# A change to a kernel

A Trainium2 kernel in raw Bass. Each change is traced through the code before it is run; then its result is given, and at the end why.

## The inputs

The reference program's inputs, by name, type and shape:

~~~text
dense_ctx: float32 [1024, 16]
ids: int32 [1024, 39]
tbl_0: float32 [12500, 16]
tbl_1: float32 [1000, 16]
tbl_2: float32 [1250, 16]
tbl_3: float32 [12500, 16]
tbl_4: float32 [125000, 16]
tbl_5: float32 [1000, 16]
tbl_6: float32 [1000, 16]
tbl_7: float32 [12500, 16]
tbl_8: float32 [1250, 16]
tbl_9: float32 [12500, 16]
tbl_10: float32 [1000, 16]
tbl_11: float32 [12500, 16]
tbl_12: float32 [1250, 16]
tbl_13: float32 [1250, 16]
tbl_14: float32 [1000, 16]
tbl_15: float32 [1000, 16]
tbl_16: float32 [1000, 16]
tbl_17: float32 [1000, 16]
tbl_18: float32 [125000, 16]
tbl_19: float32 [12500, 16]
tbl_20: float32 [125000, 16]
tbl_21: float32 [1000, 16]
tbl_22: float32 [12500, 16]
tbl_23: float32 [12500, 16]
tbl_24: float32 [1250, 16]
tbl_25: float32 [125000, 16]
tbl_26: float32 [12500, 16]
tbl_27: float32 [125000, 16]
tbl_28: float32 [125000, 16]
tbl_29: float32 [12500, 16]
tbl_30: float32 [1250, 16]
tbl_31: float32 [125000, 16]
tbl_32: float32 [1250, 16]
tbl_33: float32 [1250, 16]
tbl_34: float32 [1000, 16]
tbl_35: float32 [1000, 16]
tbl_36: float32 [12500, 16]
tbl_37: float32 [1250, 16]
tbl_38: float32 [1000, 16]
W_top1: float32 [272, 512]
b_top1: float32 [512]
W_top2: float32 [512, 256]
b_top2: float32 [256]
W_top3: float32 [256, 1]
L0_rec_w0: float32 [1521, 128]
L0_rec_b0: float32 [128]
L0_rec_w1: float32 [4992, 128]
L0_rec_b1: float32 [128]
L0_rec_w2: float32 [4992, 128]
L0_rec_b2: float32 [128]
~~~

## The kernel

This version passes the check below. Lines that stand in the diff are not repeated here, as marked.

~~~python
from contextlib import ExitStack
import concourse.bass as bass
from concourse import mybir
FIELDS, DIM, BATCH, MAPS = 39, 16, 1024, 128
PART = 128
TILES_G = 4
GROUPS_B = 4
TILES_B = TILES_G * GROUPS_B
BLOCKS = BATCH // PART
BATCH_T = PART // DIM
GROUP_N = TILES_G * PART
BLOCK_N = PART * DIM
DELTAS = FIELDS // 2 + 1
SHIFTS = 3
ROWS = SHIFTS * FIELDS
PAIR_K = -(-DELTAS // SHIFTS)
# ... lines 17 to 23 stand in the diff
LAG = 2
SLOTS_G = TILES_G * CHUNKS
# ... lines 26 to 32 stand in the diff
    return sum(width(k) for k in range(c + 1) if k not in ACT_CHUNKS)
def act_steps(c):
# ... lines 35 to 42 stand in the diff
    def at(self, per_block, value):
        if isinstance(self.block, int):
            return per_block * self.block + value
        if per_block not in self.bases:
            self.bases[per_block] = self.engine.snap(self.block * per_block)
        return self.bases[per_block] + value
    def wait(self, sem, per_block, value):
        v = self.at(per_block, value)
        if not isinstance(v, int) or v > 0:
            self.engine.wait_ge(sem, v)
def cin_kernel(nc, ids, tables, dense_t, sel, mask, ident, ident_b, w0ab, b0, w1, b1, w2, b2,
               wt1, bt1, wt2, bt2, wt3, out):
    fp32, f32r, bf16 = mybir.dt.float32, mybir.dt.float32r, mybir.dt.bfloat16
    ALU, ACT = mybir.AluOpType, mybir.ActivationFunctionType
    ctx = ExitStack()
    with ctx:
        def sb(name, shape, dt=fp32):
            return ctx.enter_context(nc.sbuf_tensor(name, shape, dt))
        def pb(name, shape, dt=fp32):
            return ctx.enter_context(nc.psum_tensor(name, shape, dt))
        def sem(name):
            return ctx.enter_context(nc.semaphore(name))
        sel_sb = sb("sel_sb", [ROWS, PAIR_K + 1, ROWS], bf16)
# ... lines 66 to 72 stand in the diff
        b0_col = sb("b0_col", [PART, 1])
        b1_row = sb("b1_row", [PART, MAPS])
        b2_col = sb("b2_col", [PART, 1])
        b2_16 = sb("b2_16", [PART, 1])
        wt1_sb = sb("wt1_sb", [PART, 2, HIDDEN1])
        wt1_ctx = sb("wt1_ctx", [DIM, HIDDEN1])
        wt2_sb = sb("wt2_sb", [PART, HIDDEN1 // PART, HIDDEN2])
        wt3_sb = sb("wt3_sb", [PART, HIDDEN2 // PART])
        bt1_col = sb("bt1_col", [PART, HIDDEN1 // PART])
        bt2_col = sb("bt2_col", [PART, HIDDEN2 // PART])
        dense_sb = sb("dense_sb", [DIM, BATCH])
        idx = sb("idx", [PART, FIELDS], mybir.dt.int32)
        emb = sb("emb", [PART, FIELDS * DIM])
        emb_rest = sb("emb_rest", [PART, FIELDS * DIM])
        emb3 = sb("emb3", [PART, ROWS, DIM], bf16)
        x0_parts = sb("x0_parts", [ROWS, BATCH * DIM], bf16)
# ... lines 89 to 94 stand in the diff
        dve_part = sb("dve_part", [PART, 2, 2, MAPS])
        x2_t = sb("x2_t", [PART, TILES_G, MAPS])
        x0_diag = sb("x0_diag", [PART, TILES_G, COLS, BATCH_T])
# ... lines 98 to 108 stand in the diff
        p_ps = pb("p_ps", [PART, 512])
        sh_ps = pb("sh_ps", [PART, 512])
        sh_b = sh_ps[:, :].bitcast(bf16)
        s_const = sem("s_const")
        s_w1 = sem("s_w1")
        s_late = sem("s_late")
        s_idx = sem("s_idx")
        s_emb = sem("s_emb")
# ... lines 117 to 128 stand in the diff
        s_x0t = sem("s_x0t")
        s_sh = sem("s_sh")
# ... lines 131 to 136 stand in the diff
        s_diag = sem("s_diag")
        s_p = sem("s_p")
        s_pe = sem("s_pe")
        s_z1 = sem("s_z1")
        s_top = sem("s_top")
        s_hid = sem("s_hid")
        s_out = sem("s_out")
        def shared_use(n, j):
            if isinstance(n.block, int) and n.block == 0 and j == 0:
                return 0, 3
            return 7, 2 + j
        G4 = GROUPS_B
        T16 = TILES_B
        block = ctx.enter_context(nc.Block())
        @block.sync
        def _(sp):
            sp.dma_start(idx[:, :], ids[0:PART, :]).then_inc(s_idx, 16)
            consts = [(sel_sb[:, :, :], sel), (mask_sb[:, :], mask), (ident_sb[:, :], ident),
                      (identb_sb[:, :], ident_b), (w0_raw, w0ab),
                      (b0_col[:, :], b0.rearrange("(p a) -> p a", a=1)),
                      (b2_col[:, :], b2.rearrange("(p a) -> p a", a=1)),
                      (b1_row[:, :], b1.rearrange("(a s) -> a s", a=1).broadcast_to([PART, MAPS]))]
            for dst, src in consts:
                sp.dma_start(dst, src).then_inc(s_const, 16)
            w1_v = w1.rearrange("(i j) s -> j i s", j=PART)
            sp.dma_start(w1_raw[:, 0:FIELDS * MAPS].rearrange("p (i s) -> p i s", s=MAPS), w1_v).then_inc(s_w1, 16)
            late = [(w2_sb[:, :, :], w2.rearrange("(i j) s -> j i s", j=PART)),
                    (wt1_sb[:, :, :], wt1[0:2 * PART, :].rearrange("(k p) m -> p k m", p=PART)),
                    (wt1_ctx[:, :], wt1[2 * PART:2 * PART + DIM, :]),
                    (wt2_sb[:, :, :], wt2.rearrange("(k p) m -> p k m", p=PART)),
                    (wt3_sb[:, :], wt3),
                    (bt1_col[:, :], bt1),
                    (bt2_col[:, :], bt2),
                    (dense_sb[:, :], dense_t)]
            for dst, src in late:
                sp.dma_start(dst, src).then_inc(s_late, 16)
            def next_indices(b):
                n = Count(sp, b)
                n.wait(s_emb, 16 * FIELDS, 16 * FIELDS)
                row = (b + 1) * PART if isinstance(b, int) else sp.snap((b + 1) * PART)
                sp.dma_start(idx[:, :], ids[bass.ds(row, PART), :]).then_inc(s_idx, 16)
# ... lines 178 to 184 stand in the diff
        def _(pool):
            def gather(f):
                pool.indirect_dma_start(emb[:, f * DIM:(f + 1) * DIM], None, tables[f],
                                        bass.IndirectOffsetOnAxis(ap=idx[:, f:f + 1], axis=0)).then_inc(s_emb, 16)
            def diagonal(n, tile):
                g, t = divmod(tile, TILES_G)
                n.wait(s_x0t, G4, g + 1)
                n.wait(s_p, T16, tile - TILES_G + 1)
                pool.tensor_tensor(x0_diag[:, t, :, :],
                                   x0_t[:, g % 2, t, :].unsqueeze(2).broadcast_to([PART, COLS, BATCH_T]),
# ... lines 195 to 233 stand in the diff
                e3 = emb3[:, :, :].rearrange("p a d -> p (a d)")
                w = FIELDS * DIM
                n.wait(s_emb, 16 * FIELDS, 2 * 16 * FIELDS)
                n.wait(s_sh, 7, 2 if isinstance(n.block, int) and n.block == 0 else 1)
# ... lines 238 to 243 stand in the diff
                act.activation(w1_hi[:, a:e], w1_raw[:, a:e], ACT.Copy).then_inc(s_whi, 1)
            act.wait_ge(s_const, 16 * 8)
            act.activation(b2_16[:, :], b2_col[:, :], ACT.Copy, scale=float(DIM)).then_inc(s_b2, 1)
            def x0_parts_out(n, nxt, half, use):
                n.wait(s_sh, *use)
                start = (n.block + nxt) * BLOCK_N
                if not isinstance(start, int):
                    start = act.snap(start)
                dst = x0_parts[:, bass.ds(start, BLOCK_N)].rearrange("p (b d) -> p d b", d=DIM)
                src = sh_b[0:ROWS, :].rearrange("p (d b) -> p d b", b=PART)
                act.activation(dst[:, 8 * half:8 * half + 8, :], src, ACT.Copy).then_inc(s_shfree, 1)
            def rep_out(n, g):
                n.wait(s_sel, 8 * G4, 8 * g + 1)
                n.wait(s_pair, 7 * G4, 7 * g)
                n.wait(s_x0t, G4, g)
                act.activation(x0_rep[:, :], sel_ps[0:ROWS, :], ACT.Copy).then_inc(s_rep, 1)
# ... lines 260 to 269 stand in the diff
                act.activation(x1_hi[g % 2][:, :], x1_ps[:, :], ACT.Identity, bias=b0_col[:, :]).then_inc(s_xhi, 1)
            def scale_chunk(n, tile, c):
                g, t = divmod(tile, TILES_G)
                n.wait(s_t, CHUNKS * T16, CHUNKS * tile + c + 1)
                if c == ACT_CHUNKS[0]:
                    n.wait(s_x0t, G4, g + 1)
                    n.wait(s_x2, T16, tile - 1)
                for w in range(PER):
                    i = PER * c + w
                    ins = act.activation(act_part[:, tile % 2, PER * ACT_CHUNKS.index(c) + w, :],
                                         t_ps[:, (CHUNKS * tile + c) % BANKS, w * MAPS:(w + 1) * MAPS],
                                         ACT.Copy, scale=x0_t[:, g % 2, t, i:i + 1])
                ins.then_inc(s_act, 1)
            def p_out(n, tile, first_block):
                n.wait(s_p, T16, tile + 1)
                if tile == 0 and not first_block:
                    n.wait(s_sh, *shared_use(n, 1)[:1], shared_use(n, 1)[1] + 1)
                    n.wait(s_z1, 1, 0)
                b = BATCH_T * (tile % TILES_B)
                act.activation(p_sb[:, :, b:b + BATCH_T],
                               p_ps[:, 0:COLS * BATCH_T].rearrange("p (i b) -> p i b", b=BATCH_T),
                               ACT.Copy).then_inc(s_pe, 1)
            def z_out(n, which, done, use=None):
                start = (n.block - 1) * PART
                if not isinstance(start, int):
                    start = act.snap(start)
                if which == 0:
                    n.wait(s_pe, *done)
                    act.activation(z[:, 0, bass.ds(start, PART)], p_sb[:, FIELDS, :], ACT.Copy).then_inc(s_z1, 1)
                else:
# ... lines 300 to 305 stand in the diff
            def body(b, last=False):
                n = Count(act, b)
                first = isinstance(b, int) and b == 0
                for slot in range(TILES_B * CHUNKS):
                    tile, c = divmod(slot, CHUNKS)
                    g, sg = divmod(slot, SLOTS_G)
                    ahead = not (last and g == GROUPS_B - 1)
                    if c in ACT_CHUNKS:
                        scale_chunk(n, tile, c)
                    if sg == 0 and ahead:
# ... lines 316 to 323 stand in the diff
                        z_out(n, 0, (T16, 0))
                    if not first and slot == Z_FIRST + Z_SLOTS - 1:
                        z_out(n, 1, None, filled(n, 1))
                    if not last and slot == PREP_SLOTS[0] - 8:
                        parts(n)
                    if not last and slot in PREP_SLOTS:
                        half = PREP_SLOTS.index(slot)
                        x0_parts_out(n, 1, half, filled(n, 4 + half))
            start = Count(act, 0)
            act.wait_ge(s_emb, 16 * FIELDS)
            e3 = emb3[:, :, :].rearrange("p a d -> p (a d)")
# ... lines 335 to 344 stand in the diff
                body(b)
            body(BLOCKS - 1, last=True)
            end = Count(act, BLOCKS)
            for tile in (-2, -1):
                p_out(end, tile, True)
            z_out(end, 0, (T16, 0))
# ... lines 351 to 372 stand in the diff
                g, t = divmod(tile, TILES_G)
                seq = CHUNKS * tile + c
                if c == 0 and t == 0:
                    n.wait(s_xhi, G4, g + 1)
# ... lines 377 to 383 stand in the diff
                dst = t_ps[:, seq % BANKS, 0:width(c) * MAPS]
                hi, lo = (x[g % 2][:, t * PART:(t + 1) * PART] for x in (x1_hi, x1_lo))
                pe.matmul(dst, hi, w1_hi[:, cols], start=True, stop=False)
                pe.matmul(dst, hi, w1_lo[:, cols], start=False, stop=False)
                pe.matmul(dst, lo, w1_hi[:, cols], start=False, stop=True).then_inc(s_t, 1)
            def select(n, g, k):
                if k == 1:
                    n.wait(s_rep, G4, g + 1)
                else:
                    n.wait(s_pair, 7 * G4, 7 * g + (k - 1 if k else 0))
                if g == GROUPS_B:
                    n.wait(s_shfree, 3, 4)
                start = n.block * BLOCK_N + g * GROUP_N
                if not isinstance(start, int):
                    start = pe.snap(start)
# ... lines 399 to 410 stand in the diff
                                       ident_sb[0:ROWS, 0:ROWS])
                ins.then_inc(s_sh, 1)
            def turn_parts(half):
                for d in range(8):
                    ins = pe.transpose(sh_b[0:ROWS, d * PART:(d + 1) * PART], emb3[:, :, 8 * half + d],
                                       identb_sb[:, :])
                ins.then_inc(s_sh, 1)
            def products(n, tile):
                n.wait(s_x2, T16, tile + 1)
                n.wait(s_diag, T16, tile + 1)
                n.wait(s_pe, T16, tile)
                t = tile % TILES_G
                pe.matmul(p_ps[:, 0:COLS * BATCH_T], x2_t[:, t, :],
                          x0_diag[:, t, :, :].rearrange("p i b -> p (i b)"), start=True, stop=True).then_inc(s_p, 1)
            def layer2(fields):
                for i in fields:
                    ins = pe.matmul(sh_ps[:, 0:PART], w2_sb[:, i, :], p_sb[:, i, :], start=(i == 0),
                                    stop=(i == FIELDS - 1))
                if i == FIELDS - 1:
                    ins.then_inc(s_sh, 1)
            def bank_free(n, x0t, other):
                n.wait(s_x0t, G4, x0t)
                n.wait(s_shfree, 3, other)
            def body(b, last=False):
                n = Count(pe, b)
                first = isinstance(b, int) and b == 0
                for slot in range(TILES_B * CHUNKS):
                    tile, c = divmod(slot, CHUNKS)
                    g, sg = divmod(slot, SLOTS_G)
                    ahead = not (last and g == GROUPS_B - 1)
                    chunk(n, tile, c)
                    if ahead:
                        if sg == 0:
# ... lines 444 to 450 stand in the diff
                            if sg == sel_slot(k):
                                select(n, g + 1, k + 1)
                    if c == 2 and not (first and tile < LAG):
                        products(n, tile - LAG)
                    if not first and Z_FIRST <= slot < Z_FIRST + Z_SLOTS:
                        if slot == Z_FIRST:
                            n.wait(s_pe, T16, 0)
                            bank_free(n, 2, 1)
                        k = Z_PER * (slot - Z_FIRST)
                        layer2(range(k, min(k + Z_PER, FIELDS)))
                    if not last and slot in PREP_SLOTS:
                        half = PREP_SLOTS.index(slot)
                        n.wait(s_part, 2, 4)
# ... lines 464 to 469 stand in the diff
            pe.wait_ge(s_rest, 2)
            for half in range(2):
                if half:
                    pe.wait_ge(s_shfree, 1)
# ... lines 474 to 481 stand in the diff
            pe.wait_ge(s_wlo, CHUNKS)
            body(0)
            pe.wait_ge(s_late, 16 * 8)
            with pe.Fori(1, BLOCKS - 1) as b:
                body(b)
            body(BLOCKS - 1, last=True)
            end = Count(pe, BLOCKS)
            for tile in (-2, -1):
                products(end, tile)
            end.wait(s_pe, T16, 0)
            pe.wait_ge(s_shfree, 3 * (BLOCKS - 1) + 2)
            pe.wait_ge(s_x0t, G4 * BLOCKS)
# ... lines 494 to 529 stand in the diff
                dve.scalar_tensor_tensor(out=x1_lo[g % 2][:, :], in0=x1_ps[:, :], scalar=b0_col[:, :],
                                         in1=x1_hi[g % 2][:, :].bitcast(fp32), op0=ALU.add,
                                         op1=ALU.subtract).then_inc(s_xlo, 1)
            def rest(n, nxt):
                e3 = emb3[:, :, :].rearrange("p a d -> p (a d)")
                w = FIELDS * DIM
                n.wait(s_part, 2, 2 * nxt + 1)
                dve.tensor_tensor(emb_rest[:, :], emb[:, :], e3[:, 0:w], ALU.subtract).then_inc(s_rest, 1)
                n.wait(s_part, 2, 2 * nxt + 2)
                n.wait(s_rest, 2, 2 * nxt + 1)
                dve.tensor_tensor(e3[:, 2 * w:3 * w], emb_rest[:, :], e3[:, w:2 * w], ALU.subtract).then_inc(s_rest, 1)
# ... lines 541 to 549 stand in the diff
                    src = t_ps[:, (CHUNKS * tile + c) % BANKS, w * MAPS:(w + 1) * MAPS]
                    x0 = x0_t[:, g % 2, t, PER * c + w:PER * c + w + 1]
                    if step == 0:
# ... lines 553 to 584 stand in the diff
                dve.tensor_tensor(w1_lo[:, a:e], w1_raw[:, a:e], w1_hi[:, a:e].bitcast(fp32),
                                  ALU.subtract).then_inc(s_wlo, 1)
            start = Count(dve, 0)
# ... lines 588 to 598 stand in the diff
    import concourse.bacc as bacc
    from concourse.bass_utils import run_bass_kernel_spmd
    nc = bacc.Bacc("TRN2", target_bir_lowering=False, num_devices=1)
    arrays = {}
    def dram(name, a):
        a = np.ascontiguousarray(a)
        arrays[name] = a
        return nc.dram_tensor(name, a.shape, mybir.dt.from_np(a.dtype), kind="ExternalInput").ap()
    field = np.arange(FIELDS)
    sel = np.zeros((3, FIELDS, PAIR_K + 1, SHIFTS, FIELDS), ml_dtypes.bfloat16)
    for r in range(SHIFTS):
        sel[:, field, 0, r, field] = 1
    first, second = [], []
    for delta in range(DELTAS):
        k, r = divmod(delta, SHIFTS)
        sel[:, (field + delta) % FIELDS, 1 + k, r, field] = 1
        first.append(field)
        second.append((field + delta) % FIELDS)
    mask = np.repeat(np.eye(BATCH_T, dtype=np.float32), DIM, axis=0)
    w0 = np.asarray(inputs["L0_rec_w0"]).reshape(FIELDS, FIELDS, MAPS)
    i, j = np.stack(first), np.stack(second)
    w0ab = np.zeros((2, PAIR_K * SHIFTS, FIELDS, MAPS), np.float32)
    w0ab[0, :DELTAS] = w0[i, j]
    w0ab[1, 1:DELTAS] = w0[j[1:], i[1:]]
    w0ab = w0ab.reshape(2, PAIR_K, ROWS, MAPS).transpose(2, 0, 1, 3).reshape(ROWS, 2, PAIR_K * MAPS)
    args = [dram("ids", np.asarray(inputs["ids"])),
            [dram(f"tbl_{f}", np.asarray(inputs[f"tbl_{f}"])) for f in range(FIELDS)],
            dram("dense_t", np.asarray(inputs["dense_ctx"]).T),
            dram("sel", sel.reshape(ROWS, PAIR_K + 1, ROWS)), dram("mask", mask),
            dram("ident", np.eye(PART, dtype=np.float32)),
            dram("ident_b", np.eye(PART).astype(ml_dtypes.bfloat16)), dram("w0ab", w0ab)]
    for name in ("L0_rec_b0", "L0_rec_w1", "L0_rec_b1", "L0_rec_w2", "L0_rec_b2", "W_top1", "b_top1", "W_top2",
                 "b_top2", "W_top3"):
        a = np.asarray(inputs[name])
        if name in ("b_top1", "b_top2", "W_top3"):
            a = a.reshape(-1, PART).T
        args.append(dram(name, a))
    out = nc.dram_tensor("out_0", (BATCH, 1), mybir.dt.float32, kind="ExternalOutput").ap()
    cin_kernel(nc, *args, out)
    r = run_bass_kernel_spmd(nc, [arrays], core_ids=[0])
    return r.results[0]["out_0"]
~~~

## The check

Each version is built for the chip and then run in the instruction-level simulator with its race detector on. The run must end, and the outputs must be finite and agree with the reference within bounds. A version can fail by a data race, a semaphore race, a deadlock, NaN or inf, wrong values, a read of memory that it has not written, or a refusal by the build. The simulator fills memory that was never written with NaN and refuses most reads of bytes that still belong to an earlier tile.

## Change 1, to the kernel above

~~~diff
--- before.py
+++ after.py
@@ -17,7 +17,9 @@
 PER = 4
 CHUNKS = -(-FIELDS // PER)
 BANKS = 4
-ACT_CHUNKS = (1, 4, 7)
+ACT_CHUNKS = (0, 3, 5, 8)
+ACT_C = len(ACT_CHUNKS)
+SUMS = 5
 ACT_FIELDS = PER * len(ACT_CHUNKS)
 DVE_FIELDS = FIELDS - ACT_FIELDS
 COLS = FIELDS + 1
@@ -26,7 +28,12 @@
 HIDDEN1, HIDDEN2 = 512, 256
 Z_FIRST, Z_SLOTS, Z_PER = 17, 8, 5
 PREP_SLOTS = (104, 110)
-GATHERS_T = 4
+GATHERS_T = 3
+EARLY_TILE = 11
+EARLY = GATHERS_T * (TILES_B - EARLY_TILE)
+TOP_SLOT = 121
+TOP_PIECES = ((0, 256), (256, 512), (512, 768), (768, 896), (896, 1024))
+TOP_STEPS = HIDDEN1 // PART + HIDDEN2 // PART + 1
 def width(c):
     return min(PER, FIELDS - PER * c)
 def dve_steps(c):
@@ -35,8 +42,17 @@
     return sum(1 for k in range(c + 1) if k in ACT_CHUNKS)
 def sel_slot(k):
     return 4 + 4 * k
+def high_slot(k):
+    return 6 + 4 * k
+def low_slot(k):
+    return 7 + 4 * k
 def mm_slot(k):
-    return 9 + 4 * k
+    return 11 + 4 * k
+def top_steps(slot):
+    span, steps = TILES_B * CHUNKS - 1 - TOP_SLOT, (len(TOP_PIECES) - 1) * TOP_STEPS
+    def before(at):
+        return min(steps, max(0, at - TOP_SLOT) * steps // span)
+    return range(before(slot), before(slot + 1))
 class Count:
     def __init__(self, engine, block):
         self.engine, self.block, self.bases = engine, block, {}
@@ -66,7 +82,8 @@
         mask_sb = sb("mask_sb", [PART, BATCH_T])
         ident_sb = sb("ident_sb", [PART, PART])
         identb_sb = sb("identb_sb", [PART, PART], bf16)
-        w0_sb = sb("w0_sb", [ROWS, PAIR_K, MAPS])
+        w0_hi = sb("w0_hi", [ROWS, PAIR_K * MAPS], f32r)
+        w0_lo = sb("w0_lo", [ROWS, PAIR_K * MAPS], f32r)
         w1_hi = sb("w1_hi", [PART, FIELDS * MAPS], f32r)
         w1_lo = sb("w1_lo", [PART, FIELDS * MAPS], f32r)
         w2_sb = sb("w2_sb", [PART, FIELDS, MAPS])
@@ -89,6 +106,8 @@
         x0_rep = sb("x0_rep", [ROWS, GROUP_N])
         x0_t = sb("x0_t", [PART, 2, TILES_G, COLS])
         pair = sb("pair", [ROWS, 2, GROUP_N])
+        pair_hi = sb("pair_hi", [ROWS, 2, GROUP_N], f32r)
+        pair_lo = sb("pair_lo", [ROWS, 2, GROUP_N], f32r)
         x1_hi = [sb(f"x1_hi{g}", [PART, GROUP_N], f32r) for g in range(2)]
         x1_lo = [sb(f"x1_lo{g}", [PART, GROUP_N], f32r) for g in range(2)]
         act_part = sb("act_part", [PART, 2, ACT_FIELDS, MAPS])
@@ -98,11 +117,12 @@
         p_sb = sb("p_sb", [PART, COLS, PART])
         z = sb("z", [PART, 2, BATCH])
         y_sb = sb("y_sb", [1, BATCH])
+        hid1 = sb("hid1", [PART, HIDDEN1 // PART, 256])
         w1_raw = p_sb[:, :, :].rearrange("p a b -> p (a b)")
         w0_raw = act_part[0:ROWS, :, :, :].rearrange("p a b c -> p (a b c)")[:, 0:2 * PAIR_K * MAPS] \
             .rearrange("p (a k) -> p a k", a=2)
-        hid1 = p_sb[:, 0:4 * HIDDEN1 // PART, :].rearrange("p a b -> p (a b)").rearrange("p (m n) -> p m n", m=4)
-        hid2 = p_sb[:, 16:24, :].rearrange("p a b -> p (a b)").rearrange("p (m n) -> p m n", m=2)
+        hid2 = emb[:, 0:512].rearrange("p (m n) -> p m n", m=2)
+        w0_sum = pair[:, :, :].rearrange("p a n -> p (a n)")[:, 0:PAIR_K * MAPS]
         t_ps = pb("t_ps", [PART, BANKS, 512])
         sel_ps = pb("sel_ps", [PART, 512])
         x1_ps = pb("x1_ps", [PART, 512])
@@ -117,12 +137,16 @@
         s_set = sem("s_set")
         s_whi = sem("s_whi")
         s_wlo = sem("s_wlo")
+        s_w0hi = sem("s_w0hi")
+        s_w0lo = sem("s_w0lo")
         s_b2 = sem("s_b2")
         s_part = sem("s_part")
         s_rest = sem("s_rest")
         s_sel = sem("s_sel")
         s_rep = sem("s_rep")
         s_pair = sem("s_pair")
+        s_phi = sem("s_phi")
+        s_plo = sem("s_plo")
         s_mm0 = sem("s_mm0")
         s_xhi = sem("s_xhi")
         s_xlo = sem("s_xlo")
@@ -131,6 +155,7 @@
         s_shfree = sem("s_shfree")
         s_t = sem("s_t")
         s_acc = sem("s_acc")
+        s_join = sem("s_join")
         s_act = sem("s_act")
         s_sum = sem("s_sum")
         s_x2 = sem("s_x2")
@@ -178,7 +203,7 @@
             next_indices(0)
             with sp.Fori(1, BLOCKS - 1) as b:
                 next_indices(b)
-            sp.wait_ge(s_hid, 2 * (6 + 1))
+            sp.wait_ge(s_hid, TOP_STEPS * len(TOP_PIECES))
             sp.dma_start(out.rearrange("n a -> a n"), y_sb[:, :]).then_inc(s_out, 16)
             sp.wait_ge(s_out, 16)
         @block.gpsimd
@@ -195,39 +220,51 @@
                                    mask_sb[:, :].unsqueeze(1).broadcast_to([PART, COLS, BATCH_T]),
                                    ALU.mult).then_inc(s_diag, 1)
             def sum_parts(n, tile):
-                u, v = act_part[:, tile % 2, :, :], dve_part[:, tile % 2, :, :]
-                n.wait(s_act, 3 * T16, 3 * tile + 2)
-                pool.tensor_tensor(u[:, 0:4, :], u[:, 0:4, :], u[:, 4:8, :], ALU.add).then_inc(s_sum, 1)
-                n.wait(s_act, 3 * T16, 3 * tile + 3)
-                n.wait(s_sum, 4 * T16, 4 * tile + 1)
-                pool.tensor_tensor(u[:, 0:4, :], u[:, 0:4, :], u[:, 8:12, :], ALU.add).then_inc(s_sum, 1)
-                n.wait(s_sum, 4 * T16, 4 * tile + 2)
-                pool.tensor_tensor(u[:, 0:2, :], u[:, 0:2, :], u[:, 2:4, :], ALU.add).then_inc(s_sum, 1)
-                n.wait(s_acc, DVE_FIELDS * T16, DVE_FIELDS * (tile + 1))
-                n.wait(s_sum, 4 * T16, 4 * tile + 3)
-                pool.tensor_tensor(u[:, 0:2, :], u[:, 0:2, :], v, ALU.add).then_inc(s_sum, 1)
-                n.wait(s_sum, 4 * T16, 4 * tile + 4)
+                u = act_part[:, tile % 2, :, :]
+                def add(step, to, of, count):
+                    if step:
+                        n.wait(s_sum, SUMS * T16, SUMS * tile + step)
+                    pool.tensor_tensor(u[:, to:to + count, :], u[:, to:to + count, :], u[:, of:of + count, :],
+                                       ALU.add).then_inc(s_sum, 1)
+                n.wait(s_act, ACT_C * T16, ACT_C * tile + 3)
+                add(0, 4, 8, 4)
+                n.wait(s_act, ACT_C * T16, ACT_C * tile + 4)
+                add(1, 4, 12, 4)
+                add(2, 4, 6, 2)
+                add(3, 2, 4, 2)
+                n.wait(s_join, T16, tile + 1)
+                add(4, 0, 2, 2)
+                n.wait(s_sum, SUMS * T16, SUMS * (tile + 1))
                 n.wait(s_p, T16, tile - TILES_G + 1)
                 pool.tensor_tensor(x2_t[:, tile % TILES_G, :], u[:, 0, :], u[:, 1, :], ALU.add).then_inc(s_x2, 1)
-            def body(b, last=False):
+            def body(b, rest=True, early=True):
                 n = Count(pool, b)
                 for tile in range(TILES_B):
-                    if not last and tile == 0:
-                        n.wait(s_idx, 16, 32)
-                        n.wait(s_rest, 2, 2)
+                    starts = early and tile == EARLY_TILE
+                    if starts:
+                        n.wait(s_idx, 16, 48)
+                        n.wait(s_rest, 2, 4)
                     diagonal(n, tile)
-                    if not last:
-                        for f in range(GATHERS_T * tile, min(GATHERS_T * (tile + 1), FIELDS)):
+                    if rest and tile < EARLY_TILE:
+                        for f in range(EARLY + GATHERS_T * tile, min(EARLY + GATHERS_T * (tile + 1), FIELDS)):
+                            gather(f)
+                    if early and tile >= EARLY_TILE:
+                        for f in range(GATHERS_T * (tile - EARLY_TILE), GATHERS_T * (tile - EARLY_TILE + 1)):
                             gather(f)
                     sum_parts(n, tile)
             pool.wait_ge(s_idx, 16)
             for f in range(FIELDS):
                 gather(f)
+            pool.wait_ge(s_idx, 32)
+            pool.wait_ge(s_rest, 2)
+            for f in range(EARLY):
+                gather(f)
             pool.wait_ge(s_const, 16 * 8)
             body(0)
-            with pool.Fori(1, BLOCKS - 1) as b:
+            with pool.Fori(1, BLOCKS - 2) as b:
                 body(b)
-            body(BLOCKS - 1, last=True)
+            body(BLOCKS - 2, early=False)
+            body(BLOCKS - 1, rest=False, early=False)
         @block.scalar
         def _(act):
             def parts(n):
@@ -238,6 +275,8 @@
                 act.activation(e3[:, 0:w], emb[:, :], ACT.Copy).then_inc(s_part, 1)
                 n.wait(s_rest, 2, 3)
                 act.activation(e3[:, w:2 * w], emb_rest[:, :], ACT.Copy).then_inc(s_part, 1)
+            act.wait_ge(s_set, 2)
+            act.activation(w0_hi[:, :], w0_sum, ACT.Copy).then_inc(s_w0hi, 1)
             act.wait_ge(s_w1, 16)
             for c in range(CHUNKS):
                 a, e = c * PER * MAPS, min((c + 1) * PER, FIELDS) * MAPS
@@ -260,10 +299,15 @@
             def x0t_out(n, g, use):
                 n.wait(s_sh, *use)
                 n.wait(s_acc, DVE_FIELDS * T16, DVE_FIELDS * TILES_G * (g - 1))
-                n.wait(s_act, 3 * T16, 3 * TILES_G * (g - 1))
+                n.wait(s_act, ACT_C * T16, ACT_C * TILES_G * (g - 1))
                 n.wait(s_diag, T16, TILES_G * (g - 1))
                 src = sh_ps[:, :].rearrange("p (t r) -> p t r", t=TILES_G)[:, :, 0:FIELDS]
                 act.activation(x0_t[:, g % 2, :, 0:FIELDS], src, ACT.Copy).then_inc(s_x0t, 1)
+            def pair_high(n, g, k):
+                n.wait(s_pair, 7 * G4, 7 * g + k + 1)
+                n.wait(s_mm0, 7 * G4, 7 * g + k - 1)
+                half = (7 * g + k) % 2
+                act.activation(pair_hi[:, half, :], pair[:, half, :], ACT.Copy).then_inc(s_phi, 1)
             def x1_high(n, g):
                 n.wait(s_mm0, 7 * G4, 7 * (g + 1))
                 n.wait(s_t, CHUNKS * T16, CHUNKS * TILES_G * (g - 1))
@@ -300,6 +344,19 @@
                     n.wait(s_sh, *use)
                     act.activation(z[:, 1, bass.ds(start, PART)], sh_ps[:, 0:PART], ACT.Identity,
                                    bias=b2_16[:, :]).then_inc(s_shfree, 1)
+            def top_out(step):
+                piece, m = divmod(step, TOP_STEPS)
+                a, e = TOP_PIECES[piece]
+                src = (sel_ps, x1_ps)[step % 2]
+                act.wait_ge(s_top, step + 1)
+                if m < 4:
+                    ins = act.activation(hid1[:, m, 0:e - a], src[:, 0:e - a], ACT.Relu, bias=bt1_col[:, m:m + 1])
+                elif m < 6:
+                    ins = act.activation(hid2[:, m - 4, 0:e - a], src[:, 0:e - a], ACT.Relu,
+                                         bias=bt2_col[:, m - 4:m - 3])
+                else:
+                    ins = act.activation(y_sb[:, a:e], src[0:1, 0:e - a], ACT.Copy)
+                ins.then_inc(s_hid, 1)
             def filled(n, j):
                 per, value = shared_use(n, j)
                 return per, value + 1
@@ -316,8 +373,14 @@
                         rep_out(n, g + 1)
                     if sg == 5 and ahead:
                         x0t_out(n, g + 1, filled(n, (0, 2, 3, 6)[g]))
+                    for k in range(PAIR_K):
+                        if sg == high_slot(k) and ahead:
+                            pair_high(n, g + 1, k)
                     if sg == mm_slot(PAIR_K - 1) + 1 and ahead:
                         x1_high(n, g + 1)
+                    if last:
+                        for step in top_steps(slot - 1):
+                            top_out(step)
                     if c == 4 and not (first and tile < LAG):
                         p_out(n, tile - LAG, first)
                     if not first and slot == Z_FIRST:
@@ -335,10 +398,13 @@
             act.activation(e3[:, 0:FIELDS * DIM], emb[:, :], ACT.Copy).then_inc(s_part, 1)
             act.wait_ge(s_rest, 1)
             act.activation(e3[:, FIELDS * DIM:2 * FIELDS * DIM], emb_rest[:, :], ACT.Copy).then_inc(s_part, 1)
+            act.wait_ge(s_late, 16 * 8)
             for half in range(2):
                 x0_parts_out(start, 0, half, (0, half + 1))
             rep_out(start, 0)
             x0t_out(start, 0, (0, 3))
+            for k in range(PAIR_K):
+                pair_high(start, 0, k)
             x1_high(start, 0)
             body(0)
             with act.Fori(1, BLOCKS - 1) as b:
@@ -351,22 +417,8 @@
             act.wait_ge(s_sh, 7 * (BLOCKS - 1) + 2 + 4 + 1)
             act.activation(z[:, 1, BATCH - PART:BATCH], sh_ps[:, 0:PART], ACT.Identity,
                            bias=b2_16[:, :]).then_inc(s_shfree, 1)
-            act.wait_ge(s_late, 16 * 8)
-            for half in range(2):
-                base = 7 * half
-                for m in range(4):
-                    act.wait_ge(s_top, base + m + 1)
-                    if m == 0 and half == 1:
-                        act.wait_ge(s_top, 6)
-                    act.activation(hid1[:, m, :], t_ps[:, m, :], ACT.Relu, bias=bt1_col[:, m:m + 1]).then_inc(s_hid, 1)
-                for m in range(2):
-                    act.wait_ge(s_top, base + 4 + m + 1)
-                    if m == 0 and half == 1:
-                        act.wait_ge(s_top, 7)
-                    act.activation(hid2[:, m, :], (sel_ps, x1_ps)[m][:, :], ACT.Relu,
-                                   bias=bt2_col[:, m:m + 1]).then_inc(s_hid, 1)
-                act.wait_ge(s_top, base + 7)
-                act.activation(y_sb[:, 512 * half:512 * half + 512], p_ps[0:1, :], ACT.Copy).then_inc(s_hid, 1)
+            for step in range((len(TOP_PIECES) - 1) * TOP_STEPS, len(TOP_PIECES) * TOP_STEPS):
+                top_out(step)
         @block.tensor
         def _(pe):
             def chunk(n, tile, c):
@@ -377,7 +429,7 @@
                     n.wait(s_xlo, G4, g + 1)
                 back_tile, back_c = divmod(seq - BANKS, CHUNKS)
                 if back_c in ACT_CHUNKS:
-                    n.wait(s_act, 3 * T16, 3 * back_tile + act_steps(back_c))
+                    n.wait(s_act, ACT_C * T16, ACT_C * back_tile + act_steps(back_c))
                 else:
                     n.wait(s_acc, DVE_FIELDS * T16, DVE_FIELDS * back_tile + dve_steps(back_c))
                 cols = slice(c * PER * MAPS, (c * PER + width(c)) * MAPS)
@@ -399,12 +451,17 @@
                 pe.matmul(sel_ps[0:ROWS, :], sel_sb[:, k, :], x0_parts[:, bass.ds(start, GROUP_N)],
                           start=True, stop=True).then_inc(s_sel, 1)
             def layer0(n, g, k):
-                n.wait(s_pair, 7 * G4, 7 * g + k + 1)
+                n.wait(s_phi, 7 * G4, 7 * g + k + 1)
+                n.wait(s_plo, 7 * G4, 7 * g + k + 1)
                 if k == 0:
                     n.wait(s_xlo, G4, g)
-                pe.matmul(x1_ps[:, :], w0_sb[:, k, :], pair[:, (7 * g + k) % 2, :], start=(k == 0),
+                hi, lo = (x[:, k * MAPS:(k + 1) * MAPS] for x in (w0_hi, w0_lo))
+                half = (7 * g + k) % 2
+                pe.matmul(x1_ps[:, :], hi, pair_hi[:, half, :], start=(k == 0), stop=False)
+                pe.matmul(x1_ps[:, :], hi, pair_lo[:, half, :], start=False, stop=False)
+                pe.matmul(x1_ps[:, :], lo, pair_hi[:, half, :], start=False,
                           stop=(k == PAIR_K - 1)).then_inc(s_mm0, 1)
-            def turn_x0(n, g, use, before_x0t):
+            def turn_x0(n, g):
                 n.wait(s_rep, G4, g + 1)
                 for t in range(TILES_G):
                     ins = pe.transpose(sh_ps[:, t * PART:t * PART + ROWS], x0_rep[:, t * PART:(t + 1) * PART],
@@ -444,7 +501,7 @@
                             select(n, g + 1, 0)
                         if sg == 4:
                             bank_free(n, g + 1, (1, 2, 2, 4)[g])
-                            turn_x0(n, g + 1, None, None)
+                            turn_x0(n, g + 1)
                         for k in range(PAIR_K):
                             if sg == mm_slot(k):
                                 layer0(n, g + 1, k)
@@ -464,6 +521,36 @@
                         n.wait(s_rest, 2, 4)
                         bank_free(n, 4, 2 + half)
                         turn_parts(half)
+                    if last:
+                        if slot == TOP_SLOT:
+                            pe.wait_ge(s_pair, 7 * G4 * BLOCKS)
+                            pe.wait_ge(s_xlo, G4 * BLOCKS)
+                            pe.wait_ge(s_z1, BLOCKS - 1)
+                            pe.wait_ge(s_shfree, 3 * (BLOCKS - 1) + 2)
+                        for step in top_steps(slot):
+                            top(step)
+            def top(step):
+                piece, m = divmod(step, TOP_STEPS)
+                a, e = TOP_PIECES[piece]
+                w = e - a
+                dst = (sel_ps, x1_ps)[step % 2]
+                if step >= 2:
+                    pe.wait_ge(s_hid, step - 1)
+                if m < 4:
+                    mc = slice(m * PART, (m + 1) * PART)
+                    pe.matmul(dst[:, 0:w], wt1_sb[:, 0, mc], z[:, 0, a:e], start=True, stop=False)
+                    pe.matmul(dst[:, 0:w], wt1_sb[:, 1, mc], z[:, 1, a:e], start=False, stop=False)
+                    ins = pe.matmul(dst[:, 0:w], wt1_ctx[:, mc], dense_sb[:, a:e], start=False, stop=True)
+                elif m < 6:
+                    mc = slice((m - 4) * PART, (m - 3) * PART)
+                    pe.wait_ge(s_hid, TOP_STEPS * piece + 4)
+                    for k in range(4):
+                        ins = pe.matmul(dst[:, 0:w], wt2_sb[:, k, mc], hid1[:, k, 0:w], start=(k == 0), stop=(k == 3))
+                else:
+                    pe.wait_ge(s_hid, TOP_STEPS * piece + 6)
+                    for k in range(2):
+                        ins = pe.matmul(dst[0:1, 0:w], wt3_sb[:, k:k + 1], hid2[:, k, 0:w], start=(k == 0), stop=(k == 1))
+                ins.then_inc(s_top, 1)
             start = Count(pe, 0)
             pe.wait_ge(s_const, 16 * 8)
             pe.wait_ge(s_part, 2)
@@ -474,8 +561,8 @@
                 turn_parts(half)
             pe.wait_ge(s_shfree, 2)
             select(start, 0, 0)
-            turn_x0(start, 0, None, None)
-            pe.wait_ge(s_set, 2)
+            turn_x0(start, 0)
+            pe.wait_ge(s_w0lo, 1)
             for k in range(PAIR_K):
                 select(start, 0, k + 1)
                 layer0(start, 0, k)
@@ -494,36 +581,21 @@
             layer2(range(FIELDS))
             pe.wait_ge(s_z1, BLOCKS)
             pe.wait_ge(s_shfree, 3 * (BLOCKS - 1) + 3)
-            pe.wait_ge(s_acc, DVE_FIELDS * T16 * BLOCKS)
-            pe.wait_ge(s_act, 3 * T16 * BLOCKS)
-            pe.wait_ge(s_pe, T16 * BLOCKS)
-            for half in range(2):
-                cols = slice(512 * half, 512 * half + 512)
-                for m in range(4):
-                    mc = slice(m * PART, (m + 1) * PART)
-                    if half:
-                        pe.wait_ge(s_hid, m + 1)
-                    pe.matmul(t_ps[:, m, :], wt1_sb[:, 0, mc], z[:, 0, cols], start=True, stop=False)
-                    pe.matmul(t_ps[:, m, :], wt1_sb[:, 1, mc], z[:, 1, cols], start=False, stop=False)
-                    pe.matmul(t_ps[:, m, :], wt1_ctx[:, mc], dense_sb[:, cols], start=False, stop=True).then_inc(s_top, 1)
-                for m in range(2):
-                    mc = slice(m * PART, (m + 1) * PART)
-                    for k in range(4):
-                        pe.wait_ge(s_hid, 7 * half + k + 1)
-                        ins = pe.matmul((sel_ps, x1_ps)[m][:, :], wt2_sb[:, k, mc], hid1[:, k, :],
-                                        start=(k == 0), stop=(k == 3))
-                    ins.then_inc(s_top, 1)
-                for k in range(2):
-                    pe.wait_ge(s_hid, 7 * half + 4 + k + 1)
-                    ins = pe.matmul(p_ps[0:1, :], wt3_sb[:, k:k + 1], hid2[:, k, :], start=(k == 0), stop=(k == 1))
-                ins.then_inc(s_top, 1)
+            for step in range((len(TOP_PIECES) - 1) * TOP_STEPS, len(TOP_PIECES) * TOP_STEPS):
+                top(step)
         @block.vector
         def _(dve):
             def pair_product(n, g, k):
                 n.wait(s_sel, 8 * G4, 8 * g + k + 2)
                 n.wait(s_rep, G4, g + 1)
+                n.wait(s_phi, 7 * G4, 7 * g + k - 1)
+                dve.tensor_tensor(pair[:, (7 * g + k) % 2, :], sel_ps[0:ROWS, :], x0_rep[:, :], ALU.mult).then_inc(s_pair, 1)
+            def pair_low(n, g, k):
+                n.wait(s_phi, 7 * G4, 7 * g + k + 1)
                 n.wait(s_mm0, 7 * G4, 7 * g + k - 1)
-                dve.tensor_tensor(pair[:, (7 * g + k) % 2, :], sel_ps[0:ROWS, :], x0_rep[:, :], ALU.mult).then_inc(s_pair, 1)
+                half = (7 * g + k) % 2
+                dve.tensor_tensor(pair_lo[:, half, :], pair[:, half, :], pair_hi[:, half, :].bitcast(fp32),
+                                  ALU.subtract).then_inc(s_plo, 1)
             def x1_low(n, g):
                 n.wait(s_xhi, G4, g + 1)
                 n.wait(s_t, CHUNKS * T16, CHUNKS * TILES_G * (g - 1))
@@ -541,9 +613,9 @@
             def add_chunk(n, tile, c):
                 g, t = divmod(tile, TILES_G)
                 n.wait(s_t, CHUNKS * T16, CHUNKS * tile + c + 1)
-                if c == 0:
+                if dve_steps(c) == width(c):
                     n.wait(s_x0t, G4, g + 1)
-                    n.wait(s_sum, 4 * T16, 4 * (tile - 1))
+                    n.wait(s_act, ACT_C * T16, ACT_C * tile + 1)
                 for w in range(width(c)):
                     step = dve_steps(c) - width(c) + w
                     acc = dve_part[:, tile % 2, step % 2, :]
@@ -553,32 +625,44 @@
                         ins = dve.scalar_tensor_tensor(out=acc, in0=src, scalar=x0, in1=b1_row[:, :],
                                                        op0=ALU.mult, op1=ALU.add)
                     elif step == 1:
-                        ins = dve.tensor_scalar(acc, src, x0, None, ALU.mult)
+                        ins = dve.scalar_tensor_tensor(out=acc, in0=src, scalar=x0, in1=act_part[:, tile % 2, 0, :],
+                                                       op0=ALU.mult, op1=ALU.add)
                     else:
                         n.wait(s_acc, DVE_FIELDS * T16, DVE_FIELDS * tile + step - 1)
                         ins = dve.scalar_tensor_tensor(out=acc, in0=src, scalar=x0, in1=acc,
                                                        op0=ALU.mult, op1=ALU.add)
                     ins.then_inc(s_acc, 1)
+            def join(n, tile):
+                n.wait(s_acc, DVE_FIELDS * T16, DVE_FIELDS * (tile + 1))
+                dve.tensor_tensor(act_part[:, tile % 2, 0, :], dve_part[:, tile % 2, 0, :],
+                                  dve_part[:, tile % 2, 1, :], ALU.add).then_inc(s_join, 1)
             def body(b, last=False):
                 n = Count(dve, b)
+                first = isinstance(b, int) and b == 0
                 for slot in range(TILES_B * CHUNKS):
                     tile, c = divmod(slot, CHUNKS)
                     g, sg = divmod(slot, SLOTS_G)
                     ahead = not (last and g == GROUPS_B - 1)
                     if c not in ACT_CHUNKS:
                         add_chunk(n, tile, c)
+                    if c == 1 and not (first and tile == 0):
+                        join(n, tile - 1)
                     if ahead:
                         for k in range(PAIR_K):
                             if sg == sel_slot(k):
                                 pair_product(n, g + 1, k)
+                            if sg == low_slot(k):
+                                pair_low(n, g + 1, k)
                         if sg == mm_slot(PAIR_K - 1) + 2:
                             x1_low(n, g + 1)
                     if not last and slot == PREP_SLOTS[0] - 8:
                         rest(n, 1)
             dve.memset(x0_t[:, :, :, FIELDS:COLS], 1.0).then_inc(s_set, 1)
             dve.wait_ge(s_const, 16 * 8)
-            dve.tensor_tensor(w0_sb[:, :, :].rearrange("p k s -> p (k s)"), w0_raw[:, 0, :], w0_raw[:, 1, :],
+            dve.tensor_tensor(w0_sum, w0_raw[:, 0, :], w0_raw[:, 1, :],
                               ALU.add).then_inc(s_set, 1)
+            dve.wait_ge(s_w0hi, 1)
+            dve.tensor_tensor(w0_lo[:, :], w0_sum, w0_hi[:, :].bitcast(fp32), ALU.subtract).then_inc(s_w0lo, 1)
             for c in range(CHUNKS):
                 a, e = c * PER * MAPS, min((c + 1) * PER, FIELDS) * MAPS
                 dve.wait_ge(s_whi, c + 1)
@@ -588,11 +672,13 @@
             rest(start, 0)
             for k in range(PAIR_K):
                 pair_product(start, 0, k)
+                pair_low(start, 0, k)
             x1_low(start, 0)
             body(0)
             with dve.Fori(1, BLOCKS - 1) as b:
                 body(b)
             body(BLOCKS - 1, last=True)
+            join(Count(dve, BLOCKS), -1)
 def kernel(**inputs):
     import numpy as np
     import ml_dtypes
~~~

### Trace

1. The diff, hunk by hunk.
   - Constants: ACT_CHUNKS is (0,3,5,8), ACT_C=4, SUMS=5, ACT_FIELDS=16, DVE_FIELDS=23; GATHERS_T=3, EARLY=15; new top-MLP pieces and slots.
   - Buffers: `w0_hi/w0_lo` and `pair_hi/pair_lo` in f32r, a separate `hid1`; `hid2` aliases `emb`, `w0_sum` aliases `pair`.
   - Semaphores: s_w0hi, s_w0lo, s_phi, s_plo, s_join.
   - SP: the final s_hid count.
   - Pool: a new sum tree and early gathers.
   - ACT: the w0 split, `pair_high`, `top_out`.
   - PE: a three-product layer0 and interleaved `top`.
   - DVE: `pair_low`, `join`, the step 1 seed.

2. Does SBUF still fit? Bytes per partition:
   - sel 1872, mask 32, idents 768, w0 7168, w1 39936, w2 19968: 69744.
   - b0, b1_row, b2 524; wt1 4096, ctx 2048, wt2 4096; wt3, bt1, bt2 32; dense 4096: 84636.
   - idx 156, emb and rest 4992, emb3 3744, x0_parts 32768: 126296.
   - x0_rep 2048, x0_t 1280, pair 4096, hi/lo 8192, x1 8192: 150104.
   - act_part 16384, dve_part 2048, x2_t 2048, x0_diag 5120, p_sb 20480, z 8192, y 4096, hid1 4096: 212568.

   The Trainium skill's SBUF page gives about 208 KiB usable; counting about 212,800 bytes, about 200 remain. Rounding small tensors to 32 bytes adds 168. It fits narrowly; the rounding rule is not printed. PSUM stays at 4+4 banks.

3. w0 split. DVE writes `w0_sum` (896 of pair's 1024 floats) and raises s_set to 2. ACT waits 2, writes `w0_hi`, s_w0hi=1. DVE waits that, writes `w0_lo`, s_w0lo=1. PE waits s_w0lo, which also covers w0_hi. Does the first `pair_product` destroy w0_sum? ACT has read it (s_w0hi), and DVE's own read is complete too: the product waits for select 1 (s_sel 2), which PE issues only after its wait for s_w0lo. `w0_raw` lies in act_part; ACT writes there only after s_set 2. PE lost its s_set wait, but the ones column is read by Pool after s_x0t, and ACT had s_set 2 before that. Closed.

4. Pair ring, j=7g+k, half j%2, 28 per block so parity holds. Product j waits s_phi>=j-1, so high(j-2) has read `pair`. What of low(j-2)? Product j needs select(k+1), at PE slot 4+4k, after layer0(k-2) at slot 3+4k, which waited s_plo. `pair_high` and `pair_low` wait s_mm0>=j-1, so layer0(j-2) has released both halves, and low(j-2)'s read of pair_hi precedes that matmul. Low j reads after s_phi j+1. The slots run 4, 6, 7, 11 for k=0 and 28, 30, 31, 35 for k=6, then x1_high 36 and x1_low 37, all below 40. At startup PE issues select 1, then layer0(0) waits phi 1 and plo 1; DVE and ACT supply both without needing select 2. No cycle. The f32r outputs follow the forms of w1_hi and w1_lo.

5. Field sum. Chunk 0 puts fields 0..3 in u[0:4]; chunks 3, 5, 8 fill 4..15. The first DVE chunk is c=1, where dve_steps(1)=4=width, so the s_x0t and s_act 4*tile+1 waits run there. Step 1 adds u[0]; `join` then overwrites u[0] with acc0+acc1. Pool: 4:8 += 8:12 after s_act 3; += 12:16 after 4; 4:6 += 6:8; 2:4 += 4:6; after s_join, 0:2 += 2:4; then u0+u1. Every field and the bias count once. Each Pool RAW has a wait (s_sum 1, 2, 3, 4, 5).

6. Can a reused half be caught in use? ACT chunk 0 of tile waits s_x2>=tile-1, so tile-2 is fully summed, and that sum followed join(tile-2). DVE's dve_part write for tile follows s_act 4*tile+1, so it too follows that join. Tile 0 of block b joins tile -1 (index 1, matching 15) at s_acc 368b. The last join uses Count(BLOCKS). Pool's waits s_join 1, 16b+1, ..., 128 are all supplied: 15 in body 0, 16 in each of seven bodies, 1 at the end.

7. Does join make a cycle? x2(t) needs join at DVE slot c=1 of tile t+1. ACT's next demand for it is chunk 0 of tile t+2; PE's products(t) are at c=2 of t+2. Both are later.

8. Gathers. Prologue: block 0, then s_idx 32 and s_rest 2, then 15 fields of block 1. Body b tiles 0..7 gather 15..38 of b+1 (24 fields); tiles 11..15 gather 0..14 of b+2 after s_idx 16b+48 and s_rest 2b+4. Can early increments meet someone's s_emb wait? ACT waits 624(b+2), as does SP's next_indices(b+1); s_rest 2b+4 implies ACT passed, s_idx 16b+48 implies SP passed. Emb's readers are done too. SP's maximum s_idx is 128, and block 5's wait is 80+48=128. Block 6 does the rest only, block 7 none. Pool at tile 11 waits on slot 96 work (tile 9), fed by gathers ended at tile 7. No hang.

9. Top in the last body. At slot 121 group 3 uses neither sel_ps nor x1_ps; waits s_pair 224 and s_xlo 32 cover the last readers. s_z1 7 and s_shfree 23 cover z through column 895: shfree is 4 after body 0, 22 after body 6, 23 after the z of block 6. Pieces 0..3 end at 896. `top_steps` gives 28 steps by slot 158: before(159)=38*28//38=28. ACT runs slot-1, up to 158, all 28. Both sides use step%2.

10. Hang or reuse in top? PE step waits s_hid step-1, the drain of step-2. Steps come at most one per slot; m=4 needs step-1 drained, which ACT does by the same slot after scale_chunk, whose chunk PE issued first. ACT overwrites hid1 of the next piece only after s_top 7(p+1)+1, and the Trainium skill's TensorE page says matmuls complete in program order, so steps 4 and 5 have read it; hid2 likewise. Final s_hid is 35, SP's wait. hid2 on emb: ACT's own wait s_rest 2b+3 covers DVE's last emb read. The largest piece is 256, hid1's width.

11. Removed final waits on s_acc, s_act, s_pe guarded t_ps, p_ps and p_sb aliases that top no longer uses. `layer2` still has s_pe 128. Chunk's back-waits use the new per-tile counts: seq 4 returns to chunk 0, s_act 1; seq 5 to chunk 1, s_acc 4.

12. Nothing traced fails. The riskiest new access is the early gather into `emb`, closed by `n.wait(s_rest, 2, 4)` with `n.wait(s_idx, 16, 48)`. The remaining doubt is the narrow SBUF margin. The forecast is that the version passes.

Verdict before the run: it passes the check (chance of passing: 80 in 100).

### Result

The version passed the check.

## Why change 1 passed

A near version deadlocked:

~~~text
DeadlockException: Deadlock detected!
simulate(): machine quiescent with 24 timeline(s) still parked — deadlock:
  Core 0: PE waits for ACT, ACT waits for PE.
  The program has branches, so an instruction said to be still to come may never run.
  Core 0: PE is stuck at I-7672 (Matmult, kernel.py:547): s_hid (Sem135) is 31 and must be >= 32. ACT I-3993 (Activation, kernel.py:354) would add 1, but ACT is stuck at it; 2 more instructions would add to it.
  Core 0: ACT is stuck at I-3993 (Activation, kernel.py:354): s_top (Sem134) is 32 and must be >= 33. PE I-7675 (Matmult, kernel.py:547) would add 1, but comes 3 instructions after I-7672, where PE is stuck; 2 mo
~~~

From that version to this one:

~~~diff
--- before.py
+++ after.py
@@ -50,7 +50,8 @@
     return 11 + 4 * k
 def top_steps(slot):
-    last = TOP_SLOT - 1
-    span, steps = TILES_B * CHUNKS - TOP_SLOT, (len(TOP_PIECES) - 1) * TOP_STEPS
-    return range(max(0, (slot - TOP_SLOT)) * steps // span, (slot - last) * steps // span) if slot > last else range(0)
+    span, steps = TILES_B * CHUNKS - 1 - TOP_SLOT, (len(TOP_PIECES) - 1) * TOP_STEPS
+    def before(at):
+        return min(steps, max(0, at - TOP_SLOT) * steps // span)
+    return range(before(slot), before(slot + 1))
 class Count:
     def __init__(self, engine, block):
~~~

The easiest place to break was the handshake of `top_steps`. In the last body PE issues `top_steps(slot)`, while ACT drains `top_steps(slot - 1)` and so never evaluates slot 159. After the body both engines continue with steps 28 to 34. Every one of the first 28 steps must therefore fall at slot 158 or earlier.

`span, steps = TILES_B * CHUNKS - 1 - TOP_SLOT, ...` makes span 38. `before(159)` is 38*28//38 = 28, and `range(before(slot), before(slot + 1))` places step 27 at slot 158.

The near version used span 39. Slot 158 ended at 38*28//39 = 27, and slot 159 gave range(27, 28). PE issued step 27 there and ACT skipped its drain. ACT thus added 27 increments for steps 0 to 26 and 4 for steps 28 to 31. That is the printed `s_hid` of 31.

PE step 32 (piece 4, m=4) waits `TOP_STEPS * piece + 4` = 32. `s_top` stands at 32, and ACT's `top_out(32)` needs 33. The increment is on the fourth matmul, I-7675, three after I-7672.

The rule comes from the code and the message: each `s_top` step needs one matching `s_hid` drain before a later wait counts it.

The trace in hindsight. The forecast was right. Step 9 decided it: it evaluated `before(159)` and checked ACT's range up to slot 158 separately from PE's. Step 10 added the final count of 35. The result settles step 2's doubt over the narrow margin and unprinted rounding, as far as the build goes. The simulator run also bears out the early gathers of step 8 and the handshake of steps 9 and 10; a chip run is not run.

To carry over. When one engine runs a spread schedule one slot behind another, evaluate it at the loop's last slot for both engines, and check that every step before the tail is reached on each side.
